# A change to a kernel

A Trainium2 kernel in Tile for eight cores. Each change is traced through the code before it is run; then its result is given, and at the end why.

## The inputs

From the reference program:

~~~python
kernel_name = 'mk_cond_resid_d4_seqx_r8_10d49c'
~~~

The reference program's inputs, by name, type and shape, before any split over the cores:

~~~text
x: bfloat16 [128, 32, 128]
cond_8: bfloat16 [128, 8]
L0_cond_skill_gate: bfloat16 [8, 128, 512]
L0_cond_skill_up: bfloat16 [8, 128, 512]
L0_cond_skill_down: bfloat16 [8, 512, 128]
L0_cond_shared_gate: bfloat16 [128, 512]
L0_cond_shared_up: bfloat16 [128, 512]
L0_cond_shared_down: bfloat16 [512, 128]
L1_cond_W_base: bfloat16 [128, 128]
L1_cond_b_base: bfloat16 [128]
L1_cond_As: bfloat16 [8, 16, 128]
L1_cond_Bs: bfloat16 [8, 128, 16]
L2_cond_weight: bfloat16 [8, 128, 128]
L2_cond_mask: bfloat16 [128, 128]
L2_cond_bias: bfloat16 [128]
L3_cond_W_up: bfloat16 [8, 256, 128]
L3_cond_b_up: bfloat16 [8, 256]
L3_cond_W_gate: bfloat16 [8, 256, 128]
L3_cond_b_gate: bfloat16 [8, 256]
L3_cond_W_down: bfloat16 [8, 128, 256]
L3_cond_b_down: bfloat16 [8, 128]
~~~

## The kernel

This version passes the check below.

~~~python
import concourse.bass as bass
from concourse.libnrt import CoreAddress, get_dma_mask_from_physical, logical_to_physical_core_id
from concourse import mybir
from concourse.dve_ops import TENSOR_MUL_SAT
BF = mybir.dt.bfloat16
F32 = mybir.dt.float32
AF = mybir.ActivationFunctionType
OP = mybir.AluOpType
AX = mybir.AxisListType
ET = mybir.EngineType
E, B = 8, 16
WD_ON_DVE = [0, 4, 10, 12, 14]
Z_ENGINE = "vavavpvvpvapvpvavpvappapavpvppvv"
ON_ACT = {'x2': [1, 0, 0, 0, 0], 'x3': [1, 1, 1, 1, 1], 'od': [1, 0, 1, 0, 1], 'mine': [1, 1, 1, 1, 1]}
BANKS = {'A': ['sel', 'pu', 'pu', 'sel', 'sel'], 'B': ['pu', 'pu', 'pu', 'pu', 'pu'], 'C': ['pg', 'pg', 'sel', 'pg', 'pg'], 'D': ['pg', 'pu', 'pu', 'pu', 'pu'], 'F': ['sel', 'sel', 'sel', 'sel', 'sel']}
GROUPS = [(0, 3), (3, 4), (7, 3), (10, 3), (13, 3)]
A8 = ("core_a", "core_b", "hbm")
def input_shard_spec():
    return {"x": (A8, None, None), "cond_8": (A8, None), "L3_cond_W_up": (A8, None, None),
            "L3_cond_W_gate": (A8, None, None), "L3_cond_W_down": (A8, None, None)}
def kernel(tc, ins, outs):
    nc = tc.nc
    with tc.sbuf_pool(name="sb", bufs=1) as sb, tc.sbuf_pool(name="wk", bufs=3) as wk, \
            tc.psum_pool(name="ps", bufs=1) as ps:
        body(tc, nc, ins, outs, sb, wk, ps)
def body(tc, nc, ins, outs, sb, wk, ps):
    pe, act, dve, pool, sp = nc.tensor, nc.scalar, nc.vector, nc.gpsimd, nc.sync
    def T(name, shape, dt=BF):
        return sb.tile(shape, dt, name=name)
    def P(name, shape, tag, dt=F32):
        return ps.tile(shape, dt, name=name, tag=tag, bufs={"pg": 3, "pu": 3, "sel": 2}[tag])
    def mm(out, lhsT, rhs, start=True, stop=True, **k):
        pe.matmul(out=out, lhsT=lhsT, rhs=rhs, start=start, stop=stop, **k)
    outer = tc.manual_schedule(engines={ET.PE, ET.SP})
    outer.__enter__()
    region = tc.manual_schedule(engines={ET.DVE, ET.Activation, ET.Pool})
    region.__enter__()
    cond = T("cond", [B, E])
    sp.dma_start(out=cond[:], in_=ins["cond_8"][:, :])
    x = T("x", [128, 4, 128])
    sp.dma_start(out=x[:], in_=ins["x"][:, :, :].rearrange("b (q j) d -> (b q) j d", j=4))
    act.preload_act_table(AF.Gelu_apprx_tanh)
    wb, as_, bs = T("wb", [128, 128]), T("as", [128, 128]), T("bs", [128, E, 16])
    gw, uw, dw = [], [], []
    for n in range(E + 1):
        gw.append(T(f"gw{n}", [128, 512]))
        uw.append(T(f"uw{n}", [128, 512]))
        dw.append(T(f"dw{n}", [128, 4, 128]))
    loads = {}
    def load_expert(n):
        g, u, d = [ins[f"L0_cond_shared_{k}"][:, :] if n == 0 else ins[f"L0_cond_skill_{k}"][n - 1] for k in ("gate", "up", "down")]
        loads["g", n] = sp.dma_start(out=gw[n][:], in_=g)
        loads["u", n] = sp.dma_start(out=uw[n][:], in_=u)
        sp.dma_start(out=dw[n][:], in_=d.rearrange("(p c) d -> p c d", c=4))
    w3u, w3g, w3d = T("w3u", [128, 2, 128]), T("w3g", [128, 2, 128]), T("w3d", [128, 256])
    w2, mk = T("w2", [128, 8, 128]), T("mk", [128, 128])
    sp.dma_start(out=w3u[:], in_=ins["L3_cond_W_up"][0].rearrange("(c h) d -> h c d", c=2))
    sp.dma_start(out=w3g[:], in_=ins["L3_cond_W_gate"][0].rearrange("(c h) d -> h c d", c=2))
    sp.dma_start(out=w3d[:], in_=ins["L3_cond_W_down"][0])
    sp.dma_start(out=bs[:], in_=ins["L1_cond_Bs"][:, :, :].rearrange("e o r -> o e r"))
    sp.dma_start(out=mk[:], in_=ins["L2_cond_mask"][:, :])
    bb, b2, bia = T("bb", [128, 1]), T("b2", [128, 1]), T("bia", [128, 640])
    dve.memset(bia[:], 0.0)
    load_expert(0)
    load_expert(1)
    for e in range(2, 4):
        load_expert(e)
    sp.dma_start(out=w2[:], in_=ins["L2_cond_weight"][:, :, :].rearrange("g (l o) t -> (g l) o t", l=16))
    for e in range(4, E + 1):
        load_expert(e)
    sp.dma_start(out=bb[:], in_=ins["L1_cond_b_base"][:].unsqueeze(1))
    sp.dma_start(out=b2[:], in_=ins["L2_cond_bias"][:].unsqueeze(1))
    sp.dma_start(out=bia[0:E, 0:256], in_=ins["L3_cond_b_up"][:, :])
    sp.dma_start(out=bia[0:E, 256:512], in_=ins["L3_cond_b_gate"][:, :])
    sp.dma_start(out=bia[0:E, 512:640], in_=ins["L3_cond_b_down"][:, :])
    wall, walld = T("wall", [128, 8, 512]), T("walld", [128, 8, 256])
    every = [T(f"every{g}", [16 * n, 8, 256]) for g, (_, n) in enumerate(GROUPS)]
    cctx = tc.collective(replica_groups=[list(range(8))], shared_outs=[wall[:], walld[:]] + [t[:] for t in every], sems=len(GROUPS) + 2)
    cc = cctx.__enter__()
    warm, ones = T("warm", [128, 128]), T("ones", [128, 512])
    od = [T(f"od{g}", [128, 96 + 16 * n]) for g, (_, n) in enumerate(GROUPS)]
    dve.memset(warm[:], 0.0)
    pwarm = P("pwarm", [128, 512], "sel")
    def keep_warm(n, out=pwarm):
        for _ in range(n):
            mm(out[:], warm[:], warm[:].unsqueeze(1).broadcast_to([128, 4, 128]))
    keep_warm(6)
    ident, identf = T("ident", [128, 128]), T("identf", [B, B], F32)
    pool.memset(ident[:], 0.0)
    pool.affine_select(out=ident[:], in_=ident[:], compare_op=OP.not_equal, fill=1.0, base=0, pattern=[[-1, 128]], channel_multiplier=1)
    tri = T("tri", [B, B])
    pool.memset(tri[:], 32.0)
    pool.affine_select(out=tri[:], in_=tri[:], compare_op=OP.is_ge, fill=0.0, base=0, pattern=[[1, B]], channel_multiplier=-1)
    iot = T("iot", [B, E], F32)
    pool.iota(iot[:], pattern=[[1, E]], base=0, channel_multiplier=0, allow_small_or_imprecise_dtypes=True)
    base = T("base", [1, E])
    pool.iota(base[:], pattern=[[512, E]], base=-32, channel_multiplier=0, allow_small_or_imprecise_dtypes=True)
    one, c32 = T("one", [1, B]), T("c32", [B, 1])
    pool.memset(one[:], 1.0)
    pool.memset(c32[:], 32.0)
    idw = T("idw", [B, 2, B], F32)
    for k in range(2):
        pool.tensor_scalar(out=idw[:, k], in0=ident[0:B, 0:B], scalar1=512.0 / (k + 1), scalar2=None, op0=OP.mult)
    pool.tensor_copy(out=identf[:], in_=ident[0:B, 0:B])
    xs = T("xs", [128, E, 512])
    pool.memset(xs[:, :, 0:32], 0.0)
    crep = T("crep", [B, E, 16])
    pool.tensor_copy(out=crep[:], in_=cond[:].unsqueeze(2).broadcast_to([B, E, 16]))
    pool.dma_start(out=wb[:], in_=ins["L1_cond_W_base"][:, :])
    pool.dma_start(out=as_[:], in_=ins["L1_cond_As"][:, :, :].rearrange("e r c -> (e r) c"))
    dl, ohtok = T("dl", [128, 16], F32), T("ohtok", [128, B, 32])
    dve.memset(ohtok[:], 0.0)
    dve.memset(ones[:], 1.0)
    for g, (_, n) in enumerate(GROUPS):
        dve.memset(od[g][:, 32 * n:], 0.0)
    dve.tensor_reduce(out=dl[:], in_=ident[:].rearrange("p (e l) -> p l e", e=E), axis=AX.X, op=OP.add)
    mx, mi = T("mx", [B, E]), T("mi", [B, E], mybir.dt.uint32)
    dve.max(out=mx[:], in_=cond[:])
    dve.max_index(out=mi[:], in_max=mx[:], in_values=cond[:])
    df, th, w12 = T("df", [B, 1], F32), T("th", [B, 1], F32), T("w12", [B, 2], F32)
    mif = T("mif", [B, 2], F32)
    dve.tensor_copy(out=mif[:], in_=mi[:, 0:2])
    dve.tensor_tensor(out=df[:], in0=mx[:, 0:1], in1=mx[:, 1:2], op=OP.subtract)
    oh = T("oh", [B, 2, E])
    dve.tensor_tensor(out=oh[:], in0=iot[:].unsqueeze(1).broadcast_to([B, 2, E]), in1=mif[:].unsqueeze(2).broadcast_to([B, 2, E]), op=OP.is_equal)
    act.activation(out=th[:], in_=df[:], func=AF.Tanh, scale=0.5)
    i16 = ident[0:B, 0:B]
    pcum = P("pcum", [B, E], "sel")
    mm(pcum[:], one[:], base[:], stop=False)
    mm(pcum[:], tri[:], oh[:, 0], start=False, stop=False)
    mm(pcum[:], tri[:], oh[:, 1], start=False)
    xt = T("xt", [128, 512])
    pxt = P("pxt", [128, 4, 128], "pg", BF)
    for j in range(4):
        pe.transpose(out=pxt[:, j], in_=x[:, j, :], identity=ident[:])
    pyc = P("pyc", [128, B], "pu")
    mm(pyc[:], crep[:].rearrange("b e l -> b (e l)"), i16)
    yc, yb, yc2 = T("yc", [128, B], F32), T("yb", [128, 16, B]), T("yc2", [128, B], F32)
    act.copy(out=xt[:].rearrange("p (q j) -> p j q", j=4), in_=pxt[:])
    act.copy(out=yc[:], in_=pyc[:])
    posf, junk = T("posf", [B, 2], F32), T("junk", [B, 2, E], F32)
    for k in range(2):
        dve.scalar_tensor_tensor(out=junk[:, k], in0=pcum[:], scalar=1.0, in1=oh[:, k], op0=OP.mult, op1=OP.mult, accum_out=posf[:, k:k + 1])
    prow = P("prow", [1, 72], "sel")
    mm(prow[:, 40:72], mif[:, 0:1], idw[:].rearrange("p k b -> p (k b)"))
    mm(prow[:, 32:40], c32[:], oh[:, 0], stop=False)
    mm(prow[:, 32:40], c32[:], oh[:, 1], start=False)
    for k in range(2):
        mm(prow[:, B * k:B * k + B], posf[:, k:k + 1], identf[:])
    dve.tensor_scalar(out=w12[:, 0:1], in0=th[:], scalar1=0.5, scalar2=0.5, op0=OP.mult, op1=OP.add)
    dve.tensor_scalar(out=w12[:, 1:2], in0=th[:], scalar1=-0.5, scalar2=0.5, op0=OP.mult, op1=OP.add)
    whl = T("whl", [B, 2, 2])
    dve.tensor_copy(out=whl[:, 0], in_=w12[:])
    dve.tensor_tensor(out=whl[:, 1], in0=w12[:], in1=whl[:, 0], op=OP.subtract)
    idx = T("idx", [1, 72], mybir.dt.int32)
    dve.tensor_copy(out=idx[:, 0:32], in_=prow[:, 0:32])
    dve.tensor_scalar(out=idx[:, 32:40], in0=prow[:, 32:40], scalar1=32.0, scalar2=None, op0=OP.max)
    dve.tensor_copy(out=idx[:, 40:72], in_=prow[:, 40:72])
    pw = P("pw", [128, 3, B], "sel")
    for k in range(2):
        for q in range(2):
            mm(pw[:, k], whl[:, q, k:k + 1].broadcast_to([B, 128]), i16, start=q == 0, stop=q == 1)
    mm(pw[0:E, 2], oh[:, 0], i16)
    p3 = P("p3", [128, 8, 128], "pu", BF)
    for c in range(2):
        pe.transpose(out=p3[:, c], in_=w3u[:, c], identity=ident[:])
        pe.transpose(out=p3[:, 2 + c], in_=w3g[:, c], identity=ident[:])
        pe.transpose(out=p3[:, 4 + c], in_=w3d[:, 128 * c:128 * c + 128], identity=ident[:])
    pe.transpose(out=p3[:, 6], in_=bs[:].rearrange("p e r -> p (e r)"), identity=ident[:])
    pe.transpose(out=p3[:, 7], in_=mk[:], identity=ident[:])
    mine3, mine3d, bsT, mkt = T("mine3", [128, 512]), T("mine3d", [128, 256]), T("bsT", [128, 128]), T("mkt", [128, 16, 8])
    act.copy(out=mine3[:], in_=p3[:, 0:4])
    act.copy(out=bsT[:], in_=p3[:, 6])
    def regs(engine, lo, hi, top):
        return nc.values_load_multi_w_load_instructions(idx[0:1, lo:hi], engines=[engine], min_val=0, max_val=top,
                                                        skip_runtime_bounds_check_because="slots and counts are computed above and bounded by 8 regions of 512 columns")[1]
    posv, posa, posp = regs(ET.DVE, 0, 32, 4064), regs(ET.Activation, 0, 32, 4064), regs(ET.Pool, 0, 32, 4064)
    region.__exit__(None, None, None)
    xsf = xs[:].rearrange("p e n -> p (e n)")
    moves = []
    for j in range(32):
        k, b = divmod(j, B)
        src = xt[:, 32 * b:32 * b + 32]
        n = (0, 2, 0, 1, 2, 0, 1, 2, 0, 0, 2)[j % 11]
        m = (dve.tensor_copy, act.copy, pool.tensor_copy)[n](out=xsf[:, bass.ds((posv, posa, posp)[n][j], 32)], in_=src)
        for o in moves:
            tc.declare_no_dep(m.ins, o.ins, reason="no two slots overlap")
        moves.append(m)
    region = tc.manual_schedule(engines={ET.DVE, ET.Activation, ET.Pool})
    region.__enter__()
    pool.tensor_tensor(out=wb[:], in0=wb[:], in1=ident[:], op=OP.add)
    pool.tensor_scalar(out=yc2[:], in0=yc[:], scalar1=2.0, scalar2=None, op0=OP.mult)
    pool.tensor_tensor(out=yb[:], in0=yc[:].unsqueeze(1).broadcast_to([128, 16, B]), in1=dl[:].unsqueeze(2).broadcast_to([128, 16, B]), op=OP.mult)
    bbf = T("bbf", [128, 2], F32)
    shp = {}
    def shapes(nm, et, eng):
        n = regs(et, 32, 40, 512)
        shp[nm] = [eng.shape_register(e) for e in range(E)]
        for h in range(2):
            eng.move_shape(shp[nm][4 * h:4 * h + 4], [[(1, v)] for v in n[4 * h:4 * h + 4]])
    shapes("pe", ET.PE, pe)
    dve.tensor_copy(out=mine3d[:], in_=p3[:, 4:6])
    dve.tensor_copy(out=mkt[:].rearrange("p l o -> p (l o)"), in_=p3[:, 7])
    shapes("dve", ET.DVE, dve)
    bsy = T("bsy", [128, B, 128])
    for q in range(4):
        pool.tensor_tensor(out=bsy[:, 4 * q:4 * q + 4], in0=bsT[:].unsqueeze(1).broadcast_to([128, 4, 128]),
                           in1=yc2[:, 4 * q:4 * q + 4].unsqueeze(2).broadcast_to([128, 4, 128]), op=OP.mult)
    cc.remote_dma_broadcast_einops(wall[:], mine3[:], remote_sem=cc.sems[-1], repeat="R p f -> S p R f")
    tc.add_manual_dep(cc.last_trigger.ins, loads["u", 3].ins.name, mybir.DependencyInfo(mybir.DependencyClass.Sync, mybir.DependencyReason.DATA), reason="weights that are used earlier come first")
    wk12, xb = T("wk12", [128, 2, B], F32), T("xb", [128, 512])
    m2t, lt = T("m2t", [128, B, 16, 8]), T("lt", [128, B, 128])
    pieces = {}
    def l_piece(q):
        p = pieces["l", q] = P("pl", [128, 4, 128], "sel")
        mm(p[:], wb[:], ident[:].unsqueeze(1).broadcast_to([128, 4, 128]), stop=False)
        mm(p[:], as_[:], bsy[:, 4 * q:4 * q + 4], start=False)
    def l_out(q):
        act.copy(out=lt[:, 4 * q:4 * q + 4], in_=pieces["l", q][:])
    def m2_piece(q):
        p = pieces["m", q] = P("psel", [128, 2, 16, B], "sel")
        for k in range(2):
            mm(p[:, k], w2[:, 2 * q + k, :], yb[:])
    def m2_out(q):
        dve.tensor_tensor(out=m2t[:, :, :, 2 * q:2 * q + 2].rearrange("p b l o -> p o l b"), in0=pieces["m", q][:],
                          in1=mkt[:, :, 2 * q:2 * q + 2].rearrange("p l o -> p o l").unsqueeze(3).broadcast_to([128, 2, 16, B]), op=OP.mult)
    wsu, wsd = [T(f"wsu{b}", [128, 512]) for b in range(B)], [T(f"wsd{b}", [128, 256]) for b in range(B)]
    ei = {}
    def ws_begin():
        cc.wait_inc(cc.sems[-1], 16, acquire=[wall[:]])
        ei[0], ei[1] = regs(ET.Pool, 40, 56, 3584), regs(ET.DVE, 40, 56, 3584)
    def wsd_begin():
        cc.wait_inc(cc.sems[-2], 16, acquire=[walld[:]])
        ei[2] = regs(ET.Pool, 56, 72, 1792)
    def ws(b):
        on_dve = b % 4 == 3
        (dve if on_dve else pool).tensor_copy(out=wsu[b][:], in_=wall[:].rearrange("p r f -> p (r f)")[:, bass.ds(ei[on_dve][b], 512)])
    def wsd_copy(b):
        on_dve = False
        (dve if on_dve else pool).tensor_copy(out=wsd[b][:], in_=walld[:].rearrange("p r f -> p (r f)")[:, bass.ds(ei[2 + on_dve][b], 256)])
    def send_d():
        cc.remote_dma_broadcast_einops(walld[:], mine3d[:], remote_sem=cc.sems[-2], repeat="R p f -> S p R f")
        tc.add_manual_dep(cc.last_trigger.ins, loads["g", E - 1].ins.name, mybir.DependencyInfo(mybir.DependencyClass.Sync, mybir.DependencyReason.DATA), reason="the experts' weights come first")
    ohs = T("ohs", [E, B])
    def small_out():
        act.copy(out=wk12[:], in_=pw[:, 0:2])
        act.copy(out=ohs[:], in_=pw[0:E, 2])
        pool.tensor_copy(out=ohtok[0:E], in_=ohs[:].unsqueeze(2).broadcast_to([E, B, 32]))
    def small_late():
        pool.tensor_copy(out=bbf[:, 0:1], in_=bb[:])
        pool.tensor_copy(out=bbf[:, 1:2], in_=b2[:])
    ys = T("ys", [128, E * 512])
    hx, py, pgs, pus, ges = {}, {}, {}, {}, {}
    def down(i):
        n, c = divmod(i, 4)
        if c == 0:
            py[n] = P("py", [128, 512], "sel")
            if n == 0:
                mm(py[0][:], ident[:], xt[:], stop=False)
        if n == 0:
            mm(py[0][:], dw[0][:, c, :], hx.pop(i)[:], start=False, stop=c == 3)
            return
        r = shp["pe"][n - 1]
        mm(py[n][:].shape_from_register(r), dw[n][:, c, :], hx.pop(i)[:].shape_from_register(r), start=c == 0, stop=c == 3)
    def y_out(n):
        if n == 0:
            act.copy(out=xb[:], in_=py[0][:])
            return
        d, a, y = shp["dve"][n - 1], shp["act"][n - 1], ys[:, 512 * (n - 1):512 * n]
        if n == E:
            dve.custom_op(TENSOR_MUL_SAT, out=y.shape_from_register(d), in0=ones[:].shape_from_register(d), in1=py[n][:].shape_from_register(d), s0=3.3e38, s1=-3.3e38)
        else:
            act.activation(out=y.shape_from_register(a), in_=py[n][:].shape_from_register(a), func=AF.Copy)
    def first(w, p, i):
        n, c = divmod(i, 4)
        if n == 0:
            return mm(p[:], w[0][:, c::4], xt[:])
        r = shp["pe"][n - 1]
        g = pe.matmul(out=p[:].shape_from_register(r), lhsT=w[n][:, c::4], rhs=xs[:, n - 1].shape_from_register(r), start=True, stop=True)
        if i == 4 and w is gw:
            for m in moves:
                tc.add_manual_dep(g.ins, m.ins.name, mybir.DependencyInfo(mybir.DependencyClass.Sync, mybir.DependencyReason.DATA), reason="all slots are filled")
    def gate(i):
        pgs[i] = P("pg", [128, 512], "pg")
        first(gw, pgs[i], i)
    def up(i):
        pus[i] = P("pu", [128, 512], "pu")
        first(uw, pus[i], i)
    def gelu(i):
        ges[i] = wk.tile([128, 512], BF, name="gx", bufs=10)
        if i < 4:
            act.activation(out=ges[i][:], in_=pgs.pop(i)[:], func=AF.Gelu_apprx_tanh)
        else:
            a = shp["act"][i // 4 - 1]
            act.activation(out=ges[i][:].shape_from_register(a), in_=pgs.pop(i)[:].shape_from_register(a), func=AF.Gelu_apprx_tanh)
        if i == 3:
            shapes("act", ET.Activation, act)
    def prod(i):
        hx[i] = wk.tile([128, 512], BF, name="hx", bufs=16)
        if i < 4:
            dve.tensor_tensor(out=hx[i][:], in0=ges.pop(i)[:], in1=pus.pop(i)[:], op=OP.mult)
        else:
            d = shp["dve"][i // 4 - 1]
            dve.custom_op(TENSOR_MUL_SAT, out=hx[i][:].shape_from_register(d), in0=ges.pop(i)[:].shape_from_register(d),
                          in1=pus.pop(i)[:].shape_from_register(d), s0=3.3e38, s1=-3.3e38)
    def ws_dve(q):
        if q == 0:
            ws_begin()
            for b in range(B):
                if b % 4 != 3:
                    ws(b)
            send_d()
            small_late()
        ws(4 * q + 3)
    kinds = {"g": gate, "u": up, "G": gelu, "H": prod, "d": down, "Y": y_out, "l": l_piece, "L": l_out, "m": m2_piece, "M": m2_out,
             "w": ws_dve, "s": lambda q: small_out()}
    script = ("g0 g1 g2 u0 G0 u1 G1 u2 H0 G2 g3 H1 g4 s0 u3 G3 g5 d0 H2 G4 G5 g6 u4 g7 H3 d1 G6 G7 g8 u5 d2 G8 H4 g9 H5 u6 g10 G9 d3 H6 G10 u7 g11 u8 l0 H7 Y0 H8 G11 "
              "g12 u9 L0 g13 u10 H9 m0 H10 g14 u11 G12 u12 M0 G13 l1 G14 H11 g15 g16 L1 H12 u13 g17 d4 H13 d5 u14 d6 u15 H14 G15 d7 u16 G16 m1 H15 G17 g18 H16 Y1 g19 "
              "u17 G18 u18 M1 l2 G19 H17 u19 L2 H18 m2 H19 M2 m3 g20 g21 g22 M3 u20 G20 u21 u22 G21 l3 G22 H20 g23 H21 g24 L3 g25 d8 H22 u23 d9 d10 u24 w0 d11 G23 "
              "u25 w1 G24 d12 d13 H23 G25 d14 g26 H24 d15 Y2 g27 G26 g28 H25 u26 G27 d16 u27 H26 G28 d17 g29 u28 H27 Y3 g30 d18 G29 g31 H28 u29 G30 d19 d20 H29 G31 "
              "u30 d21 g32 H30 Y4 g33 u31 g34 G32 d22 H31 d23 G33 u32 u33 G34 d24 H32 g35 d25 Y5 u34 H33 d26 G35 d27 H34 u35 d28 Y6 d29 H35 d30 d31 d32 w2 Y7 d33 d34 "
              "d35 w3 Y8")
    for w in script.split():
        kinds[w[0]](int(w[1:]))
    wsd_begin()
    act.preload_act_table(AF.Silu)
    n_g = len(GROUPS)
    ei[3] = regs(ET.DVE, 56, 72, 1792)
    z, x2, x3 = T("z", [128, B, 2, 32]), T("x2", [128, B, 32]), T("x3", [128, B, 32])
    s3, h3 = ([T(f"{m}{g}", [128, 2, 32 * n]) for g, (_, n) in enumerate(GROUPS)] for m in ("s3_", "h3_"))
    mine = [T(f"mine{g}", [16 * n, 256]) for g, (_, n) in enumerate(GROUPS)]
    def junk(n):
        keep_warm(n, P("junk_ps", [128, 512], "sel"))
    def scaled(i):
        b, k = divmod(i, 2)
        out, w, at = z[:, b, k], wk12[:, k, b:b + 1], B * k + b
        if Z_ENGINE[i] == "v":
            dve.tensor_scalar(out=out, in0=ys[:, bass.ds(posv[at], 32)], scalar1=w, scalar2=None, op0=OP.mult)
        elif Z_ENGINE[i] == "a":
            act.activation(out=out, in_=ys[:, bass.ds(posa[at], 32)], func=AF.Copy, scale=w)
        else:
            pool.tensor_tensor(out=out, in0=ys[:, bass.ds(posp[at], 32)], in1=w.broadcast_to([128, 32]), op=OP.mult)
    def wd(b):
        v = b in WD_ON_DVE
        (dve if v else pool).tensor_copy(out=wsd[b][:], in_=walld[:].rearrange("p r f -> p (r f)")[:, bass.ds(ei[2 + v][b], 256)])
    def add_bias(kind, g, out, in_, col):
        if ON_ACT[kind][g]:
            act.activation(out=out, in_=in_, func=AF.Identity, bias=bbf[:, col:col + 1])
        else:
            dve.tensor_scalar(out=out, in0=in_, scalar1=bbf[:, col:col + 1], scalar2=None, op0=OP.add)
    def copy(kind, g):
        return act.copy if ON_ACT[kind][g] else dve.tensor_copy
    class Tail:
        def __init__(self, g):
            self.g, (self.b0, self.n) = g, GROUPS[g]
            self.bs_ = range(self.b0, self.b0 + self.n)
            self.s = slice(self.b0, self.b0 + self.n)
            self.oh = ohtok[:, self.s].rearrange("p b n -> p (b n)")
        def bank(self, name, shape, w):
            return P(f"{name}_{self.g}", shape, BANKS[w][self.g])
        def bx(self):
            self.p2 = self.bank("p2", [128, self.n, 32], "A")
            for j, b in enumerate(self.bs_):
                mm(self.p2[:, j], lt[:, b], xb[:, 32 * b:32 * b + 32], start=j == 0, stop=False, skip_group_check=True)
        def bs(self):
            for j, b in enumerate(self.bs_):
                for k in range(2):
                    mm(self.p2[:, j], lt[:, b], z[:, b, k], start=False, stop=j == self.n - 1 and k == 1, skip_group_check=True)
        def x2(self):
            add_bias("x2", self.g, x2[:, self.s], self.p2[:], 0)
        def x3m(self):
            self.p3 = self.bank("p3", [128, self.n, 32], "B")
            mm(self.p3[:], ident[:], x2[:, self.s], stop=False, skip_group_check=True)
            for j, b in enumerate(self.bs_):
                mm(self.p3[:, j], m2t[:, b].rearrange("p l o -> p (l o)"), x2[:, b], start=False, stop=j == self.n - 1, skip_group_check=True)
        def x3(self):
            add_bias("x3", self.g, x3[:, self.s], self.p3[:], 1)
        def bias(self):
            self.pgu = self.bank("pgu", [128, 4, 128], "C")[:, :, 0:32 * self.n]
            for c in range(4):
                mm(self.pgu[:, c], bia[:, 128 * c:128 * c + 128], self.oh, start=c == 0, stop=False, skip_group_check=True)
        def up(self):
            for c in range(4):
                for j, b in enumerate(self.bs_):
                    mm(self.pgu[:, c, 32 * j:32 * j + 32], wsu[b][:, 128 * c:128 * c + 128], x3[:, b], start=False, stop=c == 3 and j == self.n - 1, skip_group_check=True)
        def silu(self):
            act.activation(out=s3[self.g][:], in_=self.pgu[:, 0:2], func=AF.Silu)
        def h(self):
            dve.tensor_tensor(out=h3[self.g][:], in0=s3[self.g][:], in1=self.pgu[:, 2:4], op=OP.mult)
        def down(self):
            self.pd = self.bank("pd", [128, self.n, 32], "D")
            mm(self.pd[:], ident[:], x3[:, self.s], start=True, stop=False, skip_group_check=True)
            mm(self.pd[:], bia[:, 512:640], self.oh, start=False, stop=False, skip_group_check=True)
            for j, b in enumerate(self.bs_):
                for c in range(2):
                    mm(self.pd[:, j], wsd[b][:, 128 * c:128 * c + 128], h3[self.g][:, c, 32 * j:32 * j + 32], start=False, stop=j == self.n - 1 and c == 1, skip_group_check=True)
        def od(self):
            copy("od", self.g)(out=od[self.g][:, 0:32 * self.n].rearrange("p (t m) -> p t m", t=2), in_=self.pd[:].rearrange("p b (n t) -> p t (b n)", t=2))
        def pf(self):
            m = 16 * self.n
            self.pf_ = self.bank("pf", [96, 256], "F")
            for t in range(2):
                mm(self.pf_[:, 128 * t:128 * t + 128], od[self.g][:, m * t:m * t + 96], ident[:])
        def mine(self):
            copy("mine", self.g)(out=mine[self.g][:], in_=self.pf_[0:16 * self.n])
    tails = [Tail(g) for g in range(n_g)]
    script = ("junk:2 bx:0 wd:1 bx:1 bias:0 wd:2 bx:2 z:4 bias:1 z:0 z:6 z:5 z:1 bx:3 z:2 bias:3 z:11 z:3 z:7 z:13 z:9 z:10 z:12 z:8 bs:0 z:19 z:14 z:20 z:16 z:15 "
              "bs:1 z:17 z:18 x2:0 z:25 z:21 z:27 z:22 bs:2 z:23 x2:1 z:24 x3m:0 z:26 bx:4 wd:0 wd:5 x2:2 x3m:1 x3:0 bs:3 z:31 z:28 wd:4 x3m:2 x3:1 z:29 z:30 up:0 "
              "x2:3 wd:6 x3:2 up:1 wd:10 silu:0 wd:12 wd:9 wd:14 bs:4 wd:3 h:0 x3m:3 silu:1 bias:2 x2:4 wd:7 x3:3 up:2 h:1 down:0 wd:11 silu:2 x3m:4 wd:13 down:1 "
              "od:0 x3:4 h:2 wd:8 up:3 od:1 pf:0 wd:15 bias:4 silu:3 pf:1 mine:0 up:4 h:3 mine:1 down:2 silu:4 down:3 od:2 h:4 pf:2 od:3 down:4 mine:2 pf:3 od:4 "
              "mine:3 pf:4 mine:4")
    for w in script.split():
        f, g = w.split(":")
        if f in ("z", "wd", "junk"):
            {"z": scaled, "wd": wd, "junk": junk}[f](int(g))
        else:
            getattr(tails[int(g)], f)()
    region.__exit__(None, None, None)
    outer.__exit__(None, None, None)
    o = outs[0][:, :, :].rearrange("(r b) (n t) d -> b n r (t d)", r=8, t=2)
    for arm in tc.SwitchCoreId([ET.Pool, ET.SP], n=128):
        chip = arm.logical - arm.logical % 8
        phys = [logical_to_physical_core_id(chip + r, arm.node_id_4) for r in range(8)]
        me, peer = phys[arm.logical % 8], CoreAddress.from_physical(phys[0])
        mask = get_dma_mask_from_physical(me, phys[0])
        for g in range(n_g):
            if arm.logical % 8 == 0:
                pool.tensor_copy(out=every[g][:, 0], in_=mine[g][:])
                continue
            cc.remote_dma(every[g][:, arm.logical % 8], mine[g][:], remote_sem=cc.sems[g], pid=peer.pnc, routing_id=peer.rid, dma_engine_mask=mask)
        if arm.logical % 8 == 0:
            total = sum(bin(get_dma_mask_from_physical(p, phys[0])).count("1") for p in phys[1:])
            for g, (b0, n) in enumerate(GROUPS):
                cc.wait_inc(cc.sems[g], total, acquire=[every[g][:]])
                for lo, hi in ((0, n),) if n < 4 else ((0, 2), (2, n)):
                    sp.dma_start(out=o[b0 + lo:b0 + hi].rearrange("b n r f -> (b n) r f"), in_=every[g][16 * lo:16 * hi])
    cctx.__exit__(None, None, None)
~~~

## The check

Each version is built for the chip and then run in the instruction-level simulator with its race detector on. The run must end, and the outputs must be finite and agree with the reference within bounds. A version can fail by a data race, a semaphore race, a deadlock, NaN or inf, wrong values, a read of memory that it has not written, or a refusal by the build. The simulator fills memory that was never written with NaN and refuses most reads of bytes that still belong to an earlier tile. Tile gives a tile its slot at its first write; tiles of one tag take their slots in the order in which the code first writes them, while other ready work may be reordered; a deadlock over slots is found when the kernel is built.

## Change 1, to the kernel above

~~~diff
--- before.py
+++ after.py
@@ -11,7 +11,7 @@
 E, B = 8, 16
 WD_ON_DVE = [0, 4, 10, 12, 14]
 Z_ENGINE = "vavavpvvpvapvpvavpvappapavpvppvv"
-ON_ACT = {'x2': [1, 0, 0, 0, 0], 'x3': [1, 1, 1, 1, 1], 'od': [1, 0, 1, 0, 1], 'mine': [1, 1, 1, 1, 1]}
+ON_ACT = {'x2': [1, 0, 0, 0, 0], 'x3': [1, 1, 1, 1, 1], 'od': [1, 0, 1, 0, 1], 'mine': [1, 0, 1, 1, 1]}
 BANKS = {'A': ['sel', 'pu', 'pu', 'sel', 'sel'], 'B': ['pu', 'pu', 'pu', 'pu', 'pu'], 'C': ['pg', 'pg', 'sel', 'pg', 'pg'], 'D': ['pg', 'pu', 'pu', 'pu', 'pu'], 'F': ['sel', 'sel', 'sel', 'sel', 'sel']}
 GROUPS = [(0, 3), (3, 4), (7, 3), (10, 3), (13, 3)]
 A8 = ("core_a", "core_b", "hbm")
@@ -404,11 +404,11 @@
         def mine(self):
             copy("mine", self.g)(out=mine[self.g][:], in_=self.pf_[0:16 * self.n])
     tails = [Tail(g) for g in range(n_g)]
-    script = ("junk:2 bx:0 wd:1 bx:1 bias:0 wd:2 bx:2 z:4 bias:1 z:0 z:6 z:5 z:1 bx:3 z:2 bias:3 z:11 z:3 z:7 z:13 z:9 z:10 z:12 z:8 bs:0 z:19 z:14 z:20 z:16 z:15 "
-              "bs:1 z:17 z:18 x2:0 z:25 z:21 z:27 z:22 bs:2 z:23 x2:1 z:24 x3m:0 z:26 bx:4 wd:0 wd:5 x2:2 x3m:1 x3:0 bs:3 z:31 z:28 wd:4 x3m:2 x3:1 z:29 z:30 up:0 "
-              "x2:3 wd:6 x3:2 up:1 wd:10 silu:0 wd:12 wd:9 wd:14 bs:4 wd:3 h:0 x3m:3 silu:1 bias:2 x2:4 wd:7 x3:3 up:2 h:1 down:0 wd:11 silu:2 x3m:4 wd:13 down:1 "
-              "od:0 x3:4 h:2 wd:8 up:3 od:1 pf:0 wd:15 bias:4 silu:3 pf:1 mine:0 up:4 h:3 mine:1 down:2 silu:4 down:3 od:2 h:4 pf:2 od:3 down:4 mine:2 pf:3 od:4 "
-              "mine:3 pf:4 mine:4")
+    script = ("junk:2 bx:0 wd:1 bx:1 bias:0 wd:5 bias:1 z:4 z:0 bx:2 z:6 z:5 z:1 bx:3 z:2 bias:3 z:11 z:3 z:7 z:13 z:9 z:10 z:12 z:8 bs:0 z:19 z:14 z:20 z:16 z:15 "
+              "bs:1 z:17 z:18 x2:0 z:25 z:21 z:27 z:22 bs:2 z:23 x2:1 z:24 x3m:0 z:26 bx:4 wd:0 z:28 x2:2 x3m:1 x3:0 z:29 bs:3 z:31 wd:6 wd:4 x3m:2 x3:1 z:30 up:0 "
+              "x2:3 wd:2 x3:2 bs:4 wd:10 up:1 silu:0 wd:12 wd:3 wd:14 x2:4 wd:9 x3m:3 h:0 bias:2 silu:1 wd:7 x3m:4 x3:3 up:2 h:1 wd:11 x3:4 down:0 silu:2 wd:13 up:3 "
+              "od:0 down:1 wd:8 h:2 silu:3 pf:0 wd:15 bias:4 od:1 mine:0 up:4 h:3 pf:1 down:2 silu:4 mine:1 down:3 od:2 h:4 pf:2 od:3 down:4 mine:2 pf:3 od:4 mine:3 "
+              "pf:4 mine:4")
     for w in script.split():
         f, g = w.split(":")
         if f in ("z", "wd", "junk"):
~~~

### Trace

1. The diff, in order.
- Hunk 1: `ON_ACT['mine'][1]` goes 1 to 0, so `mine:1` uses `dve.tensor_copy` instead of `act.copy`. It touches `pf_1` (tag sel) and `mine1` in SBUF.
- Hunk 2: the tail `script` is reordered. It touches tags sel (2 banks), pu (3) and pg (3), the tiles `z`, `x2`, `x3`, `wsd`, `s3`, `h3`, `od`, `mine`, and the per-engine order of PE, ACT, DVE and Pool. No semaphore, register or shape line changes.

2. Hunk 1, operand. For g=1, n=4, so `mine[1]` is [64, 256] and `in_=self.pf_[0:16 * self.n]` is rows 0:64 of a [96, 256] fp32 tile, 1 KiB in one bank. The Trainium skill's PSUM page lets VectorE read PSUM, and the bf16 write goes to SBUF. There is one tensor input, so the two-PSUM-input rule does not apply. Legal.

3. Does Pool or the remote send still see `mine1` after the DVE write? The readers are `pool.tensor_copy(out=every[g][:, 0], in_=mine[g][:])` and `cc.remote_dma(..., mine[g][:], ...)`. Both name the tile, so the dependency follows the actual writer. The kernel has no hand-written wait that names ACT. Closed by those named operands.

4. Is the set of work complete? The `wd` entries are 1, 5, 0, 6, 4, 2, 10, 12, 3, 14, 9, 7, 11, 13, 8, 15: sixteen distinct values. The `z` entries are 4, 0, 6, 5, 1, 2, 11, 3, 7, 13, 9, 10, 12, 8, 19, 14, 20, 16, 15, 17, 18, 25, 21, 27, 22, 23, 24, 26, 28, 29, 31, 30: thirty-two distinct values. Each group stage appears once for each of g 0 to 4.

5. Does any `bs` read `z` too early? `bs:0` needs 0-5, the last being z:3, which is earlier. `bs:1` needs 6-13, the last z:8, earlier. `bs:2` needs 14-19, and z:17 and z:18 precede it. `bs:3` needs 20-25, and z:24 precedes it. `bs:4` moved forward and needs 26-31; z:28, z:29, z:31 and z:30 all precede it. No unwritten `z` is read.

6. `wd` against `down`, whose operand is `wsd[b]`. `down:0` needs 0, 1, 2; wd:2 moved late but stands before `bs:4`, well ahead. `down:1` needs 3-6; wd:3 follows wd:12, and wd:4, wd:5, wd:6 are earlier. `down:2` needs 7, 8, 9; wd:8 follows `down:1`, ahead of it. `down:3` needs 10-12, `down:4` needs 13-15, with wd:15 before `bias:4`. Engine choice still comes from `WD_ON_DVE`, with `ei[2]` and `ei[3]` loaded before the script. Satisfied.

7. Stage chains. `x2:4` follows `bs:4`; `x3m:3` and `x3m:4` follow `x2:3` and `x2:4`; `up:2` follows `x3:2` and `bias:2`; `up:3` follows `x3:3`; `up:4` follows `bias:4` and `x3:4`. `silu:3` follows `up:3`, `h:3` follows it, then `down:3`; `h:4` precedes `down:4`. `od:1` precedes `pf:1`, which precedes `mine:1`; `pf:4` follows `od:4`. Every producer is earlier in the text.

8. Tag sel, two slots: junk, p2_0, p2_3, p2_4, pgu_2, pf_0, pf_1, pf_2, pf_3, pf_4. p2_3 takes the junk bank, whose users are PE only. p2_4 needs `x2:0`, pgu_2 needs `x2:3`, pf_0 needs `x2:4`, pf_1 needs `h:2`, pf_2 needs `mine:0`, pf_3 needs `mine:1`, pf_4 needs `mine:2`. Each stands earlier. The first two follow the reads by Y7 and Y8.

9. Tag pu, three slots: p2_1, p2_2, p3_0, p3_1, p3_2, p3_3, p3_4, pd_1, pd_2, pd_3, pd_4. The releases needed from p3_1 on are `x2:1`, `x2:2`, `x3:0`, `x3:1`, `x3:2`, `x3:3`, `x3:4`, `od:1`. pd_3 comes after `x3:4` and pd_4 after `od:1`; both hold.

10. Tag pg, three slots: pgu_0, pgu_1, pgu_3, pd_0, pgu_4. pd_0 needs `h:0`; pgu_4 needs `h:1`. Both are earlier. Since every data and slot edge points backwards in one linear text, in-order queues cannot form a cycle.

11. Could interleaving spoil accumulation, now that `bias:1` precedes `bx:2` and `up:3` precedes `down:1`? The PSUM page says a `first_mm` clears its own bank and quadrants only. Live tiles hold separate banks, and each tile's sole start is its first matmul (`start=j == 0`, `start=c == 0`). Partial sums survive.

12. The riskiest new access is pf_3's reuse of the bank that DVE now reads in `mine:1`. It is closed by `mine:1` standing before `pf:3`, with the tile's release depending on that read. No fault found; the forecast is a pass.

Verdict before the run: it passes the check (chance of passing: 94 in 100).

### Result

The version passed the check.

## Why change 1 passed

A near version deadlocked:

~~~text
concourse.bass_interp.DeadlockException: Deadlock detected!
Tile junk_ps_1264 (needed by I-1265, InstMatmult from kernel.py::33) is waiting for a slot of tag 'sel' of pool 'ps' (bufs=2); all of that tag's slots are held by p2_0_1220, p2_3_1250.
If the tiles on a line above must be live at the same time, raise bufs= for their tag or give some of them another tag.
Core 0, ins I-1266, InstMatmult from kernel.py::33 deadlocked waiting for instruction I-1265, InstMatmult from kernel.py::33 to start in instruction I-1266
Core 0, ins I-1271, InstMatmult from kernel.py::33 deadlocked waiting for instruction I-1266, InstMatmult from kernel.py::33 to start in instruction I-1271
[cut]
~~~

From that version to this one:

~~~diff
--- before.py
+++ after.py
@@ -405,5 +405,5 @@
             copy("mine", self.g)(out=mine[self.g][:], in_=self.pf_[0:16 * self.n])
     tails = [Tail(g) for g in range(n_g)]
-    script = ("bx:0 wd:1 bx:1 bias:0 wd:5 bias:1 z:4 z:0 bx:2 z:6 z:5 z:1 bx:3 z:2 bias:3 z:11 z:3 z:7 z:13 junk:2 z:9 z:10 z:12 z:8 bs:0 z:19 z:14 z:20 z:16 z:15 "
+    script = ("junk:2 bx:0 wd:1 bx:1 bias:0 wd:5 bias:1 z:4 z:0 bx:2 z:6 z:5 z:1 bx:3 z:2 bias:3 z:11 z:3 z:7 z:13 z:9 z:10 z:12 z:8 bs:0 z:19 z:14 z:20 z:16 z:15 "
               "bs:1 z:17 z:18 x2:0 z:25 z:21 z:27 z:22 bs:2 z:23 x2:1 z:24 x3m:0 z:26 bx:4 wd:0 z:28 x2:2 x3m:1 x3:0 z:29 bs:3 z:31 wd:6 wd:4 x3m:2 x3:1 z:30 up:0 "
               "x2:3 wd:2 x3:2 bs:4 wd:10 up:1 silu:0 wd:12 wd:3 wd:14 x2:4 wd:9 x3m:3 h:0 bias:2 silu:1 wd:7 x3m:4 x3:3 up:2 h:1 wd:11 x3:4 down:0 silu:2 wd:13 up:3 "
~~~

The easiest place to break was the two-slot tag `sel` at the head of the tail script. `junk:2`, `bx:0`, `bx:3` and `bx:4` all draw on it, and PE's order is fixed as written by `tc.manual_schedule(engines={ET.PE, ET.SP})`.

Here `"junk:2 bx:0 ..."` comes first. `junk_ps` is written by PE alone and read by no engine, so its slot frees once its two matmuls end, and p2_3 can take it at `bx:3`. p2_4 at `bx:4` then needs `x2:0`, which follows `bs:0`; both stand earlier in the text.

The near version put `junk:2` after `z:13`, behind `bx:0` and `bx:3`. Its message says `junk_ps_1264` waits for `sel` while `p2_0_1220` and `p2_3_1250` hold all slots. p2_0 is freed only by `x2:0`, which needs `bs:0`; p2_3 only by `x2:3`, which needs `bs:3`. Both `bs` stages are PE matmuls written after the junk, so PE waits on work queued behind itself.

The deciding rule, two slots for the tag `sel` and first writes in code order, comes from `"sel": 2` in the code, the check's text and the message. The later `sel` tiles (pgu_2, then pf_0 to pf_4) each have a releasing read earlier in the script. The near version gave no program.

The trace in hindsight. The forecast was right. Step 8 decided it, with step 10's argument that every edge points backwards: it put `junk` first in `sel` and gave its bank to p2_3, "whose users are PE only".

Step 11 is false in "each tile's sole start is its first matmul". `pf` calls `mm` twice with the default `start=True`, once per t, so each pf tile has two starts; `junk:2` has two as well. Nothing is lost: each pf matmul is a complete group on its own 128 columns, and the junk result is unread.

The recounted sets (16 `wd`, 32 `z`) and the slot lists of steps 8 to 10 hold. The pass settles the doubt over DVE's read in `mine:1` and pf_3's reuse for the simulator only; the chip is not run.

To carry over. When a script on an in-order PE queue is reordered, list each tag's tiles in first-write order and check that the read freeing a slot, and the PE work that read depends on, both stand before the tile that takes the slot.
